# A change to a kernel

A Trainium2 kernel in raw Bass. Each change is traced through the code before it is run; then its result is given, and at the end why.

## The inputs

The reference program's inputs, by name, type and shape:

~~~text
L0_attn_x: float32 [2, 2048, 512]
L0_attn_Wq: float32 [512, 512]
L0_attn_Wkv: float32 [512, 128]
L0_attn_Wk: float32 [128, 512]
L0_attn_Wv: float32 [128, 512]
L0_attn_Wo: float32 [512, 512]
L0_ffn_gate_w: float32 [512, 32]
L0_ffn_w_gate: float32 [32, 512, 352]
L0_ffn_w_up: float32 [32, 512, 352]
L0_ffn_w_down: float32 [32, 352, 512]
L0_ffn_sw_gate: float32 [512, 704]
L0_ffn_sw_up: float32 [512, 704]
L0_ffn_sw_down: float32 [704, 512]
L1_attn_W_in: float32 [512, 1536]
L1_attn_b_in: float32 [1536]
L1_attn_W_out: float32 [512, 512]
L1_attn_b_out: float32 [512]
L1_attn_gamma: float32 [512]
L1_attn_beta: float32 [512]
L1_ffn_router_weight: float32 [8, 512]
L1_ffn_sh_gate: float32 [2048, 512]
L1_ffn_sh_up: float32 [2048, 512]
L1_ffn_sh_down: float32 [512, 2048]
L1_ffn_r_gate: float32 [256, 512]
L1_ffn_r_up: float32 [256, 512]
L1_ffn_r_down: float32 [512, 256]
~~~

## The kernel

This version passes the check below. Parts that the changes do not touch are left out, as marked.

~~~python
from contextlib import ExitStack
import concourse.bass as bass
import numpy as np
from concourse import mybir
ALU = mybir.AluOpType
ACT = mybir.ActivationFunctionType
AX = mybir.AxisListType
F32 = mybir.dt.float32
F32R = mybir.dt.float32r
I32 = mybir.dt.int32
U32 = mybir.dt.uint32
P = 128
D = 512
KC = D // P
B, S = 2, 2048
T = B * S
TILES = T // P
GT = 4
G = GT * P
GROUPS = T // G
# ... lines 21 to 42 left out
NROUTED = 8
# ... lines 44 to 56 left out
def scope(nc, adopted=()):
# ... lines 58 to 63 left out
    def sem(name):
        sems.append(nc.alloc_semaphore(name))
        return sems[-1]
    sb = lambda name, shape, dt=F32: ctx.enter_context(nc.sbuf_tensor(name, shape, dt))
    ps = lambda name, shape, dt=F32: ctx.enter_context(nc.psum_tensor(name, shape, dt))
    return ctx, sb, ps, sem
def f(ap):
    return ap.bitcast(F32)
def mm3(pe, out, lhs, rhs, first, last, **kw):
    pe.matmul(out, lhs[0], rhs[1], start=first, stop=False, **kw)
    pe.matmul(out, lhs[1], rhs[0], start=False, stop=False, **kw)
    return pe.matmul(out, lhs[0], rhs[0], start=False, stop=last, **kw)
class Chain:
    def __init__(self, eng, sem, base=0):
        self.eng, self.sem, self.base, self.n = eng, sem, base, 0
# ... lines 79 to 98 left out
def phase_front(nc, env):
    ctx, sb, ps, sem = scope(nc)
# ... lines 101 to 107 left out
    with ctx:
        x_sb = [sb(f"f_x{i}", [P, GT, D]) for i in range(2)]
        xn = [sb(f"f_xn{i}", [P, GT, D]) for i in range(2)]
        xT = [[sb(f"f_xT{i}{h}", [P, KC, G], F32R) for h in range(2)] for i in range(2)]
# ... lines 112 to 161 left out
        def _(sp):
# ... lines 163 to 168 left out
            def group(g, b, tok, more):
# ... lines 170 to 175 left out
                for h in range(2):
                    sp.dma_start(pick(env.xT_d[h]), f(xT[b][h][:, :, :])).then_inc(st_out[b], 16)
# ... lines 178 to 203 left out
        def _(act):
            for i, (_, dst, c, n) in enumerate(weights):
                act.wait_ge(w_in, 16 * (i + 1))
                act.activation(dst[0][:, :, :], wraw[:, 0:c, 0:n], ACT.Copy).then_inc(w_hi, 1)
# ... lines 208 to 210 left out
            def hi(g, b, more=True):
                act.wait_ge(st_free, g + 1)
                for j in range(ITEMS):
# ... lines 214 to 218 left out
                    act.activation(dest(b, j, 0), psum(b, j), ACT.Copy).then_inc(hi_done, 1)
# ... lines 220 to 226 left out
        def _(dve):
# ... lines 228 to 235 left out
            class Norm:
# ... lines 237 to 243 left out
                def variance(self):
# ... lines 245 to 249 left out
                    dve.tensor_scalar(var[:, :], mv[:, :, 1], EPS, None, ALU.add).then_inc(var_ready, 1)
# ... lines 251 to 268 left out
            def lo(g, b, n=None):
# ... lines 270 to 346 left out
def phase_route(nc, env, place, first_loads, first_built, first_split):
    ctx, sb, ps, sem = scope(nc)
    TE = TILES * E
    with ctx:
# ... lines 351 to 361 left out
        before = sb("r_before", [P, P])
        ones = sb("r_ones", [P, P])
# ... lines 364 to 430 left out
            def do(ins):
                c(ins)
                c.wait()
# ... lines 434 to 501 left out
def phase_attend(nc, env):
    ctx, sb, ps, sem = scope(nc)
# ... lines 504 to 519 left out
    with ctx:
# ... lines 521 to 590 left out
        def first_built(pool):
# ... lines 592 to 600 left out
            pool.wait_ge(k_once, 16 * B * 3)
            for i in range(R):
                persistent_keys(pool, i, 0)
            pool.wait_ge(v_once, 16 * B * 2)
# ... lines 605 to 616 left out
        def first_split(act):
            act.wait_ge(wo_in, 16)
            act.activation(wo[0][:, :, :], wraw[:, :, :], ACT.Copy).then_inc(wo_hi, 1)
# ... lines 620 to 626 left out
        xT = [sb(f"a_xT{i}", [P, 3 * P]) for i in range(2)]
# ... lines 628 to 722 left out
        def _(pe):
            pe.wait_ge(cleared, 6)
            def score(s):
# ... lines 726 to 735 left out
                lo, hi = slots(u)
                pe.matmul(psS[s % SR][:, :].rearrange("p (a k) -> p a k", a=2), qs[u % QR][:, h, :],
                          ks[:, lo:hi + 1:hi - lo, h, :], start=True, stop=True).then_inc(s_full, 1)
# ... lines 739 to 818 left out
        def _(act):
# ... lines 820 to 830 left out
            def copy_out(s):
                u, h = divmod(s, NH)
                p = h // 2
                if h % 2 and p in ON_ACT:
                    slot_free(act, u, p)
                    act.wait_ge(pT_full, u * HH + p + 1)
                    act.activation(pT[(u * HH + p) % TR][:, :], bank(u, p)[:, :], ACT.Copy).then_inc(pT_act, 1)
            def sums_out(u):
# ... lines 839 to 841 left out
                act.activation(xT[u % 2][:, :], bank(u, HH)[:, 0:3 * P], ACT.Copy).then_inc(x_out, 1)
            def inverse_out(u):
# ... lines 844 to 846 left out
                act.activation(rb[:, :, :], psR[:, :, :], ACT.Copy).then_inc(r_ready, 1)
            def out_hi(u):
# ... lines 849 to 851 left out
                act.activation(oT[0][:, :, :], o[:, :, :], ACT.Copy).then_inc(o_hi, 1)
# ... lines 853 to 866 left out
        def _(dve):
# ... lines 868 to 890 left out
            def divide(u):
# ... lines 892 to 895 left out
                dve.tensor_tensor(o[:, :, :], psO[:, :, :], rb[:, :, :], ALU.mult).then_inc(o_ready, 1)
# ... lines 897 to 905 left out
            def find_slots(u, part):
# ... lines 907 to 910 left out
                elif part == 1:
                    dve.wait_ge(found, 3 * u + 1)
                    dve.tensor_tensor(hits[:, :, :], hits[:, :, :], pos[:, u:u + 1, :].to_broadcast([P, TOPK, E]),
                                      ALU.mult).then_inc(found, 1)
                elif part == 2:
                    dve.wait_ge(found, 3 * u + 2)
                    dve.tensor_reduce(slot[:, :], hits[:, :, :], AX.X, ALU.add).then_inc(found, 1)
# ... lines 918 to 921 left out
            dve.tensor_tensor(wo[1][:, :, :], wraw[:, :, :], f(wo[0][:, :, :]), ALU.subtract).then_inc(wo_split, 1)
# ... lines 923 to 940 left out
def phase_experts(nc, env):
    ctx, sb, ps, sem = scope(nc, (env.w0_in,))
    with ctx:
# ... lines 944 to 953 left out
        xT = [sb(f"e_xT{h}", [P, KC, P], F32R) for h in range(2)]
# ... lines 955 to 959 left out
        psX = ps("e_psX", [P, KC, P])
# ... lines 961 to 1016 left out
        def _(pool):
# ... lines 1018 to 1040 left out
            def add(i):
                if not isinstance(i, int) or i:
                    pool.wait_ge(y_out, 16 * i)
                    pool.sem_inc(y_free, 1)
                pool.tensor_copy(to[:, :], env.ids[:, one(i)]).then_inc(to_ready, 1)
                pool.wait_ge(yw_ready, done(i))
                pool.wait_ge(to_ready, i + 1)
                pool.sem_inc(passed, 1)
                pool.indirect_dma_start(env.acc_d, bass.IndirectOffsetOnAxis(ap=to[:, :].bitcast(U32), axis=0),
                                        yw[:, :], None, compute_op=ALU.add).then_inc(y_out, 16)
# ... lines 1051 to 1166 left out
        def _(act):
            def split(e, half, b, start, part):
                if part == 0:
                    act.wait_ge(w_in[b], 64 * (half + 1))
                if part < 2:
                    c = slice(2 * part, 2 * part + 2)
                    act.activation(gu[b][0][:, c, :, :], raw_gu[b][:, c, :, :], ACT.Copy).then_inc(w_hi, 1)
                else:
                    if start is not None:
                        act.wait_ge(y_full, done(start - 1))
                    act.activation(wd[b][0][:, :, :], raw_d[b][:, :, :], ACT.Copy).then_inc(w_hi, 1)
            def hi_h(i):
                act.wait_ge(y_full, done(i - 1))
                act.wait_ge(hT_full, done(i))
                act.activation(hT[0][:, :, :], psH[:, :, :], ACT.Copy).then_inc(hT_hi, 1)
            def weigh(i):
# ... lines 1183 to 1185 left out
                act.activation(yw[:, :], y[:, :], ACT.Copy, scale=ws[:, 0:1]).then_inc(yw_ready, 1)
            def tile(i, b, old, j, part):
                act.wait_ge(gu_full, done(i - 1))
                act.wait_ge(xT_full, done(i))
                act.activation(xT[0][:, :, :], psX[:, :, :], ACT.Copy).then_inc(xT_hi, 1)
# ... lines 1191 to 1204 left out
        def _(dve):
# ... lines 1206 to 1209 left out
            def split(e, half, b, start, part):
# ... lines 1211 to 1217 left out
                if part < 2:
                    c = slice(2 * part, 2 * part + 2)
                    dve.tensor_tensor(gu[b][1][:, c, :, :], raw_gu[b][:, c, :, :], f(gu[b][0][:, c, :, :]),
                                      ALU.subtract)
                else:
                    dve.tensor_tensor(wd[b][1][:, :, :], raw_d[b][:, :, :], f(wd[b][0][:, :, :]), ALU.subtract)\
                       .then_inc(w_split, 1)
            def lo_h(i):
                dve.wait_ge(hT_hi, done(i))
                dve.tensor_tensor(hT[1][:, :, :], psH[:, :, :], f(hT[0][:, :, :]), ALU.subtract).then_inc(hT_split, 1)
# ... lines 1228 to 1231 left out
            def tile(i, b, old, j, part):
                dve.wait_ge(xT_hi, done(i))
                dve.tensor_tensor(xT[1][:, :, :], psX[:, :, :], f(xT[0][:, :, :]), ALU.subtract).then_inc(xT_split, 1)
# ... lines 1235 to 1241 left out
                dve.tensor_tensor(hv[:, :], sg[:, :], psU[:, 0:M], ALU.mult).then_inc(h_ready, 1)
# ... lines 1243 to 1247 left out
def phase_mix(nc, env):
    ctx, sb, ps, sem = scope(nc, (env.x0_in, env.gu0_in))
    NB = SHB
    STEPS = 3 * NB
# ... lines 1252 to 1258 stand in the diff
        wd_raw = [sb(f"b_wd_raw{i}", [P, D]) for i in range(2)]
        gu = [[sb(f"b_gu{i}{h}", [P, 2 * KC * P], F32R) for h in range(2)] for i in range(2)]
        gu_raw = [env.gu_raw0, sb("b_gu_raw1", [P, 2 * KC * P])]
# ... lines 1262 to 1264 left out
        acc, s_in, x1 = (sb("c_" + n, [P, GT, D]) for n in ("acc", "s", "x1"))
        xn = [sb(f"c_xn{i}", [P, D]) for i in range(2)]
        st = sb("c_st", [P, GT, 6])
# ... lines 1268 to 1274 stand in the diff
        kv = [kvb[:, i, :, :] for i in range(2)]
        prod = sb("c_prod", [P, GT, D])
        sqb, rsb = sb("c_sq", [P, 3, D]), sb("c_rs", [P, 3, D])
# ... lines 1278 to 1283 stand in the diff
        gamma, beta, gamma_d = (sb("i_" + n, [P, KC]) for n in ("gamma", "beta", "gamma_d"))
        ones = sb("i_ones", [P, P])
        w = (kvb[:, :, :, :].rearrange("p i a n -> p (i a) n")[:, 0:3, :],
             x1[:, 0:3, :], sqb[:, :, :], rsb[:, :, :])
        tb, tg = acc[:, 0:3, :], s_in[:, 0:3, :]
        brow, bq = prod[0:1, 0:3, :], prod[:, 3, :]
        psG = ps("b_psG", [P, G])
        psU = ps("b_psU", [P, G])
# ... lines 1292 to 1299 stand in the diff
        gu_hi, gu_split, wd_hi, wd_split = sem("b_gu_hi"), sem("b_gu_split"), sem("b_wd_hi"), sem("b_wd_split")
        g_full, u_full, d_done = sem("b_g_full"), sem("b_u_full"), sem("b_d_done")
# ... lines 1302 to 1305 left out
        var2_ready, root2_ready, r2_ready = sem("c_var2"), sem("c_root2"), sem("c_r2")
        xn_ready, x_full, x_hi, x_split = sem("c_xn"), sem("c_x_full"), sem("c_x_hi"), sem("c_x_split")
        xT_out = [sem(f"c_xT_out{i}") for i in range(2)]
        l_full, l_used, k_full, kv_ready = sem("c_l_full"), sem("c_l_used"), sem("c_k_full"), sem("c_kv")
# ... lines 1310 to 1315 stand in the diff
        small_in, made, tb_ready, tg_ready = sem("i_small_in"), sem("i_made"), sem("i_tb"), sem("i_tg")
        f_full, b_out, centred, t_out = sem("i_full"), sem("i_b_out"), sem("i_centred"), sem("i_t_out")
        kept = [sem(f"i_kept{i}") for i in range(2)]
        i_hi, i_split = sem("i_hi"), sem("i_split")
# ... lines 1320 to 1325 left out
        fold_bank = lambda u: psK[:, :] if u % 2 else psX[:, :, :].rearrange("p c k -> p (c k)")
        def wgt(b, h, c, a, k):
            return gu[b][h][:, (2 * c + a) * k:(2 * c + a + 1) * k]
        def steps():
            for it in range(GROUPS + 2):
                for k in range(STEPS):
                    after = [(g, rel) for g, rel in ((it - 1, k), (it - 2, k + STEPS)) if 0 <= g < GROUPS]
                    yield (it if it < GROUPS else None), k, after
        def tile_at(g, rel, first):
            j, rest = divmod(rel - first, 4)
            return GT * g + j if rest == 0 and 0 <= j < GT else None
        @block.sync
        def _(sp):
# ... lines 1339 to 1351 left out
            sp.dma_start(wr_raw[:, :, :], env.router_w.rearrange("(c p) n -> p c n", p=P)).then_inc(wr_in, 16)
            sp.wait_ge(gu_split, 1)
            gu_load(2)
            for g, k, after in steps():
                if g is not None:
# ... lines 1357 to 1370 left out
                    if g == 1 and k == 0:
                        sp.wait_ge(f_full, TURN + KC)
                        sp.wait_ge(i_split, KC)
                        sp.dma_start(x1[:, :, :], groups(env.x)[0]).then_inc(x_in, 16)
                    if k == 3 and g + 1 < GROUPS:
# ... lines 1376 to 1378 left out
                for n, rel in after:
                    if n + 1 < GROUPS and rel == 6:
# ... lines 1381 to 1383 left out
                    if n + 1 < GROUPS and rel == 15:
# ... lines 1385 to 1388 left out
        def _(pool):
            def rotate(t):
                b = t % 2
                pool.wait_ge(trig_in[b], 16 * (t // 2 + 1))
                pool.wait_ge(kv_ready, 2 * t + 2)
                if t:
                    pool.wait_ge(prod_ready, t)
                pool.tensor_tensor(rc[:, :, :], kv[b][:, :, 0:2 * RH],
                                   trig[b][:, 0:1, :].to_broadcast([P, 2, 2 * RH]), ALU.mult).then_inc(rot, 1)
                pairs = kv[b][:, :, 0:2 * RH].rearrange("p a (i o) -> p a i o", o=2)
                sines = trig[b][:, 1:2, :].rearrange("p a (i o) -> p a i o", o=2)
                for o in range(2):
                    pool.tensor_tensor(rs[:, :, :, o], pairs[:, :, :, 1 - o],
                                       sines[:, :, :, o].to_broadcast([P, 2, RH]), ALU.mult).then_inc(rot, 1)
                pool.wait_ge(rot, 4 * t + 3)
# ... lines 1404 to 1410 stand in the diff
                if t + 2 < TILES:
                    pool.dma_start(trig[b][:, :, :], env.trig[t + 2]).then_inc(trig_in[b], 16)
            pool.memset(ones[:, :], 1.0).then_inc(made, 1)
# ... lines 1414 to 1427 left out
            for g, k, after in steps():
                for n, rel in after:
                    if rel == 5:
                        pool.wait_ge(x1_ready, GT * (n + 1))
                        pool.dma_start(groups(env.x1_d)[n], x1[:, :, :]).then_inc(x1_out, 16)
                    if (t := tile_at(n, rel, XS + 1)) is not None:
                        pool.wait_ge(x_split, t + 1)
                        for h in range(2):
                            pool.dma_start(env.xT1_d[h, t], f(xT[t % 2][h][:, :, :])).then_inc(xT_out[t % 2], 16)
                    if (t := tile_at(n, rel, XS + 4)) is not None:
# ... lines 1438 to 1440 left out
            pool.wait_ge(x1_out, 16 * GROUPS)
        @block.tensor
        def _(pe):
            def gate_up(g, m, a):
# ... lines 1445 to 1454 left out
                for c in range(KC):
                    ins = mm3(pe, (psG, psU)[a][0:k, :], [wgt(q % 2, h, c, a, k) for h in range(2)],
                              [x2[g % 2][h][:, c, :] for h in range(2)], c == 0, c == KC - 1)
                ins.then_inc((g_full, u_full)[a], 1)
            def down_of(q):
                g, m = divmod(q, NB)
# ... lines 1461 to 1464 left out
                for j in range(GT):
                    if m == 0 and g:
                        pe.wait_ge(summed, GT * (g - 1) + j + 1)
                    ins = mm3(pe, psY[j][:, :], [h2[q % 2][h][0:k, j * P:(j + 1) * P] for h in range(2)],
                              [wd[h][0:k, m, :] for h in range(2)], m == 0, m == NB - 1)
                ins.then_inc(d_done, 1)
            def turn(t):
                pe.wait_ge(xn_ready, t + 1)
                if t == 0:
# ... lines 1474 to 1509 stand in the diff
                if BIAS <= v < MEAN:
                    pe.wait_ge(b_out, v + 1)
# ... lines 1512 to 1515 left out
                if u < TURN:
# ... lines 1517 to 1522 left out
                    pe.matmul(fold_bank(u), ones[:, :], (tb if u < MEAN else tg)[:, a, :],
# ... lines 1524 to 1526 left out
                pe.wait_ge(centred, KC) if n < KC else pe.wait_ge(b_out, 1)
# ... lines 1528 to 1531 left out
            for g, k, after in steps():
# ... lines 1533 to 1536 left out
                elif k == 2 and g is None and after and after[0] == (GROUPS - 1, 2):
                    down_of(QS - 1)
                if g == 0:
                    for u in FOLD_AT.get(k, ()):
                        fold(u)
                for n, rel in after:
# ... lines 1543 to 1554 stand in the diff
                act.wait_ge(gu_in[q % 2], 16 * (q // 2 + 1))
                if q >= 2:
                    act.wait_ge(u_full, q - 1)
                n = 2 * KC * width(q % NB)
                act.activation(gu[q % 2][0][:, 0:n], gu_raw[q % 2][:, 0:n], ACT.Copy).then_inc(gu_hi, 1)
            def wd_upper(m):
                k = width(m)
                act.wait_ge(wd_in[m % 2], 16 * (m // 2 + 1))
                act.activation(wd[0][0:k, m, :], wd_raw[m % 2][0:k, :], ACT.Copy).then_inc(wd_hi, 1)
# ... lines 1564 to 1569 left out
            def h_upper(q):
# ... lines 1571 to 1574 left out
                act.activation(h2[q % 2][0][0:k, :], hv[q % 2][0:k, :], ACT.Copy).then_inc(h_hi, 1)
# ... lines 1576 to 1579 left out
            def normed(t):
# ... lines 1581 to 1585 left out
                act.activation(xn[t % 2][:, :], x1[:, t % GT, :], ACT.Identity, bias=env.stat[:, t, 1:2],
                               scale=env.stat[:, t, 0:1]).then_inc(xn_ready, 1)
            def x_upper(t):
                act.wait_ge(x_full, t + 1)
                if t >= 2:
                    act.wait_ge(k_full, 2 * t - 2)
                    act.wait_ge(xT_out[t % 2], 32 * (t // 2))
                act.activation(xT[t % 2][0][:, :, :], psX[:, :, :], ACT.Copy).then_inc(x_hi, 1)
            def squares(t):
                act.wait_ge(kv_ready, 2 * t + 2)
                if t:
                    act.wait_ge(sq_ready, t)
                if t % GT == 0 and t >= 2 * GT:
                    act.wait_ge(nn_ready, t // GT - 1)
                for a in range(2):
                    ins = act.activation(sq[:, a, :], kv[t % 2][:, a, :], ACT.Square,
                                         accum_out=n2[t // GT % 2][:, t % GT, a:a + 1])
                ins.then_inc(sq_ready, 1)
            def fold_out(u):
                act.wait_ge(f_full, u + 1)
                if u < MEAN:
                    act.activation(bq if u == 0 else env.bkv[:, u - 1, :], fold_bank(u), ACT.Copy).then_inc(b_out, 1)
                elif u >= TURN:
                    n = u - TURN
                    if n >= 2:
                        act.wait_ge(kept[n % 2], 16 * (n // 2))
# ... lines 1612 to 1623 stand in the diff
                    q = g * NB + m
                    if k % 3 == 0:
                        gate(q)
# ... lines 1627 to 1639 left out
                for n, rel in after:
                    if rel == SUM_AT:
                        gates(n)
                    if rel == 5:
                        act.wait_ge(var_ready, n + 1)
                        act.activation(env.stat[:, GT * n:GT * n + GT, 0], var[:, :], ACT.Sqrt).then_inc(root_ready, 1)
                    if rel == 6:
# ... lines 1647 to 1649 left out
                        act.activation(env.stat[:, GT * n:GT * n + GT, 2], var2[:, :], ACT.Sqrt).then_inc(root2_ready, 1)
                    if rel in (XS + 2, XS + 6):
                        normed(GT * n + 2 + (rel - XS) // 4)
                    if (t := tile_at(n, rel, XS)) is not None:
                        x_upper(t)
                    if (t := tile_at(n, rel, XS + 4)) is not None:
                        squares(t)
                    if rel == 25:
                        act.wait_ge(nn_ready, n + 1)
                        act.activation(rn[n % 2][:, :], nn[n % 2][:, :], ACT.Sqrt).then_inc(nroot_ready, 1)
        @block.vector
        def _(dve):
            c = Chain(dve, step)
            def gu_lower(q):
                dve.wait_ge(gu_hi, q + 1)
                n = 2 * KC * width(q % NB)
                dve.tensor_tensor(gu[q % 2][1][:, 0:n], gu_raw[q % 2][:, 0:n], f(gu[q % 2][0][:, 0:n]), ALU.subtract)\
                   .then_inc(gu_split, 1)
            def wd_lower(m):
                k = width(m)
                dve.wait_ge(wd_hi, m + 1)
                dve.tensor_tensor(wd[1][0:k, m, :], wd_raw[m % 2][0:k, :], f(wd[0][0:k, m, :]), ALU.subtract)\
                   .then_inc(wd_split, 1)
            def product(q):
# ... lines 1674 to 1678 left out
                dve.tensor_tensor(hv[q % 2][0:k, :], sg[q % 2][0:k, :], psU[0:k, :], ALU.mult).then_inc(h_ready, 1)
            def h_lower(q):
                k = width(q % NB)
                dve.wait_ge(h_hi, q + 1)
                dve.tensor_tensor(h2[q % 2][1][0:k, :], hv[q % 2][0:k, :], f(h2[q % 2][0][0:k, :]), ALU.subtract)\
                   .then_inc(h_split, 1)
            def sums(g):
                dve.wait_ge(d_done, NB * (g + 1))
                dve.wait_ge(acc_in, 16 * (g + 1))
                for j in range(GT):
                    dve.tensor_tensor(acc[:, j, :], psY[j][:, :], acc[:, j, :], ALU.add).then_inc(summed, 1)
            def residual(t):
                g, j = divmod(t, GT)
# ... lines 1692 to 1695 left out
                c(dve.tensor_tensor(s_in[:, j, :], s_in[:, j, :], acc[:, j, :], ALU.mult))
                c.wait()
                dve.tensor_tensor(x1[:, j, :], s_in[:, j, :], x1[:, j, :], ALU.add).then_inc(x1_ready, 1)
                dve.wait_ge(x1_ready, t + 1)
                c(dve.bn_stats(st[:, j, :], x1[:, j, :]))
            def variance(g):
# ... lines 1702 to 1705 left out
                dve.tensor_scalar(var[:, :], mv[:, :, 1], EPS, None, ALU.add).then_inc(var_ready, 1)
            def newton(v, r, t):
                c(dve.reciprocal(r, r))
                c.wait()
                c(dve.tensor_tensor(t, r, r, ALU.mult))
                c.wait()
                c(dve.tensor_tensor(t, t, v, ALU.mult))
                c.wait()
                c(dve.tensor_scalar(t, t, -0.5, 1.5, ALU.mult, ALU.add))
                c.wait()
                return dve.tensor_tensor(r, r, t, ALU.mult)
            def deviation(g):
                r, nmr = (env.stat[:, GT * g:GT * g + GT, i] for i in range(2))
# ... lines 1719 to 1721 left out
                dve.scalar_tensor_tensor(nmr, mv[:, :, 0], -1.0, r, ALU.mult, ALU.mult).then_inc(norm_ready, 1)
                c(dve.tensor_tensor(var2[:, :], r, r, ALU.mult))
                c.wait()
                c(dve.tensor_tensor(var2[:, :], var2[:, :], mv[:, :, 1], ALU.mult))
                c.wait()
                dve.tensor_scalar(var2[:, :], var2[:, :], EPS, None, ALU.add).then_inc(var2_ready, 1)
            def deviation2(g):
                dve.wait_ge(root2_ready, g + 1)
                newton(var2[:, :], env.stat[:, GT * g:GT * g + GT, 2], tmp_2[:, :]).then_inc(r2_ready, 1)
            def x_lower(t):
# ... lines 1732 to 1748 stand in the diff
            def over_norms(g):
                dve.wait_ge(nroot_ready, g + 1)
                newton(nn[g % 2][:, :], rn[g % 2][:, :], tmp_n[:, :]).then_inc(rn_ready, 1)
            def weigh(total, factor, k):
                dve.wait_ge(w_in[k], 16)
                rows = w[k]
                if k == 0:
                    return c(dve.tensor_scalar(total, rows, factor[:, k:k + 1], None, ALU.mult))
                c.wait()
                return dve.scalar_tensor_tensor(total, rows, factor[:, k:k + 1], total, ALU.mult, ALU.add)
            def centre(a):
                dve.wait_ge(f_full, MEAN + a + 1)
                for k in range(KC):
                    dve.scalar_tensor_tensor(w[k][:, a, :], w[k][:, a, :], gamma[:, k:k + 1], fold_bank(MEAN + a),
# ... lines 1763 to 1770 stand in the diff
                    c(dve.tensor_scalar(gamma_d[:, :], gamma[:, :], 1.0 / D, None, ALU.mult))
                    c.wait()
                    weigh(tb, beta, 0)
                if 5 <= k <= 8:
# ... lines 1775 to 1782 left out
                    else:
                        c.wait()
                        dve.tensor_tensor(tb[0:1], tb[0:1], brow, ALU.add).then_inc(tb_ready, 1)
# ... lines 1786 to 1789 left out
                    fold_lower(2 * (k - 15) + 1)
            gu_lower(0)
# ... lines 1792 to 1798 stand in the diff
                    q = g * NB + m
                    if k % 3 == 1:
# ... lines 1801 to 1809 left out
                for n, rel in after:
                    if rel == SUM_AT:
                        sums(n)
                    if rel in (3, 4):
                        residual(GT * n + 2 * (rel - 3))
                        residual(GT * n + 2 * (rel - 3) + 1)
                    if rel == 5:
                        variance(n)
                    if rel == 6:
                        deviation(n)
                    if rel == 7:
                        deviation2(n)
# ... lines 1822 to 1829 stand in the diff
                    if rel == 25:
# ... lines 1831 to 1839 stand in the diff
    STEPS = 3 * NB
    QS = GROUPS * NB
    M_AT, C_AT, COMB_AT, A_AT = 12, 24, 26, 30
    with ctx:
# ... lines 1844 to 1860 left out
        a = sb("m_a", [P, B, KC])
        bout = sb("m_bout", [1, D])
        ones = sb("m_ones", [1, P])
# ... lines 1864 to 1882 left out
        scaled, m_hi, xn_used = sem("m_scaled"), sem("m_hi"), sem("d_xn_used")
# ... lines 1884 to 1890 left out
        GB = GROUPS // B
        def steps():
            for it in range(GROUPS + 1):
# ... lines 1894 to 1922 left out
        def _(sp):
# ... lines 1924 to 1941 left out
            sp.dma_start(bout[:, :], env.b_out.unsqueeze(0)).then_inc(bout_in, 16)
# ... lines 1943 to 1978 left out
        def _(pool):
            pool.memset(ones[:, :], 1.0).then_inc(ready, 1)
# ... lines 1981 to 1983 left out
            for j in range(GT):
                pool.wait_ge(out[j], 16 * GROUPS)
        @block.tensor
        def _(pe):
# ... lines 1988 to 2015 left out
            def matrix(u):
                _, b, n = u
                if n == 0:
                    pe.wait_ge(scaled, b + 1)
# ... lines 2020 to 2024 left out
            def bias(u):
# ... lines 2026 to 2031 left out
                pe.matmul(bank(u)[:, :], ones[:, :], bout[:, :], start=False, stop=True).then_inc(p_full, 1)
            def product(u):
                t = u[1]
                g, j = divmod(t, GT)
                if t % (GT * GB) == 0:
                    pe.wait_ge(p_used, number["matrix", g // GB, KC - 1] + 1)
# ... lines 2038 to 2060 left out
        def _(act):
            def gu_upper(q):
# ... lines 2063 to 2065 left out
                act.activation(gu[q % 2][0][:, :, :, :], gu_raw[q % 2][:, :, :, :], ACT.Copy).then_inc(gu_hi, 1)
            def wd_upper(m):
                act.wait_ge(wd_in[m % 2], 16 * (m // 2 + 1))
                act.activation(wd[0][:, m, :], wd_raw[m % 2][:, :], ACT.Copy).then_inc(wd_hi, 1)
# ... lines 2070 to 2074 left out
            def h_upper(q):
# ... lines 2076 to 2078 left out
                act.activation(h2[q % 2][0][:, :], hv[q % 2][:, :], ACT.Copy).then_inc(h_hi, 1)
# ... lines 2080 to 2085 left out
            def normed(t):
# ... lines 2087 to 2090 left out
                act.activation(xn[t % 2][:, :], x1[:, t % GT, :], ACT.Identity, bias=env.stat[:, t, 1:2],
                               scale=env.stat[:, t, 0:1]).then_inc(xn_ready, 1)
# ... lines 2093 to 2095 left out
            for g, k, before in steps():
# ... lines 2097 to 2109 left out
                if (u := use_at(g, k, "matrix")) is not None:
                    _, b, n = u
                    act.wait_ge(p_full, number[u] + 1)
                    if n == 0 and b:
                        act.wait_ge(p_full, number["tile", GT * GB * b - 1] + 1)
                    act.activation(m2[0][:, n, :], bank(u)[:, :], ACT.Copy).then_inc(m_hi, 1)
# ... lines 2116 to 2121 left out
        def _(dve):
            c = Chain(dve, step)
            def do(ins):
                c(ins)
                c.wait()
            def gu_lower(q):
                dve.wait_ge(gu_hi, q + 1)
                dve.tensor_tensor(gu[q % 2][1][:, :, :, :], gu_raw[q % 2][:, :, :, :], f(gu[q % 2][0][:, :, :, :]),
                                  ALU.subtract).then_inc(gu_split, 1)
            def wd_lower(m):
                dve.wait_ge(wd_hi, m + 1)
                dve.tensor_tensor(wd[1][:, m, :], wd_raw[m % 2][:, :], f(wd[0][:, m, :]), ALU.subtract)\
                   .then_inc(wd_split, 1)
            def product(q):
                g, m = divmod(q, NB)
# ... lines 2137 to 2140 left out
                ins = dve.tensor_tensor(hv[q % 2][:, :], sg[q % 2][:, :], psU[:, :], ALU.mult)
                if routed(m):
                    do(ins)
                    dve.wait_ge(cmb_in, 16 * (g + 1))
                    ins = dve.tensor_tensor(hv[q % 2][:, :], hv[q % 2][:, :], cmb[:, :], ALU.mult)
                ins.then_inc(h_ready, 1)
            def h_lower(q):
                dve.wait_ge(h_hi, q + 1)
# ... lines 2149 to 2156 stand in the diff
                    ins = dve.tensor_scalar(aw[:, n, :], aw[:, n, :], a[:, b, n:n + 1], None, ALU.mult)
                ins.then_inc(scaled, 1)
            def choose():
                for t in range(TILES):
                    c(dve.max(v8[:, t, :], env.logits1[:, t, :]))
                c.wait()
                dve.tensor_tensor(e[:, :], v8[:, :, 1], v8[:, :, 0], ALU.subtract).then_inc(diff, 1)
            def combine():
                dve.wait_ge(exped, 1)
                do(dve.tensor_scalar(w0[:, :], e[:, :], 1.0, None, ALU.add))
                do(dve.reciprocal(w0[:, :], w0[:, :]))
                do(dve.tensor_tensor(e[:, :], e[:, :], w0[:, :], ALU.mult))
                dve.tensor_tensor(comb[:, :], e[:, :], w0[:, :], ALU.add).then_inc(combined, 1)
            def projected(u):
# ... lines 2171 to 2175 left out
                dve.scalar_tensor_tensor(res[:, j, :], bank(u)[:, :], env.stat[:, t, 2:3], cb[:, :], ALU.mult, ALU.add)\
# ... lines 2177 to 2179 left out
                dve.tensor_tensor(res[:, j, :], res[:, j, :], xn[t % 2][:, :], ALU.add).then_inc(xn_used, 1)
            def finish(t):
# ... lines 2182 to 2184 left out
                do(dve.tensor_tensor(res[:, j, :], res[:, j, :], y[j % 2][:, :], ALU.mult))
                dve.tensor_tensor(res[:, j, :], res[:, j, :], x1[:, j, :], ALU.add).then_inc(res_ready, 1)
# ... lines 2187 to 2190 left out
            for g, k, before in steps():
# ... lines 2192 to 2204 left out
                if g is not None and g % GB == 0 and k == 10:
                    scale(g // GB)
# ... lines 2207 to 2210 left out
                if (u := use_at(g, k, "matrix")) is not None:
                    dve.wait_ge(m_hi, KC * u[1] + u[2] + 1)
                    dve.tensor_tensor(m2[1][:, u[2], :], bank(u)[:, :], f(m2[0][:, u[2], :]), ALU.subtract)\
# ... lines 2214 to 2222 left out
def program(nc, env):
    dram = lambda name, shape, dt=F32: nc.dram_tensor(name, shape, dt, kind="Internal").ap()
    env.xn_d = dram("xn_d", [T + P, D])
    env.qk_d = dram("qk_d", [2, 2, D, T])
    env.v_d = dram("v_d", [T, NH * HD])
    env.xT_d = dram("xT_d", [2, GROUPS, P, KC, G])
    env.ids_d = dram("ids_d", [MAXT * P, 2])
    env.s_d = dram("s_d", [T, D])
    env.acc_d = dram("acc_d", [T + P, D])
    env.x1_d = dram("x1_d", [T, D])
    env.xT1_d = dram("xT1_d", [2, TILES, P, KC, P])
    env.wqT_d = dram("wqT_d", [P, KC, D + P])
    env.comb_d = dram("comb_d", [TILES, P])
    ctx = ExitStack()
    with ctx:
# ... lines 2238 to 2244 stand in the diff
            env.x0 = [sbe(f"b_x0{h}", [P, KC, G], F32R) for h in range(2)]
            env.gu_raw0 = sbe("b_gu_raw0", [P, 2 * KC * P])
            env.x0_in, env.gu0_in = nc.alloc_semaphore("b_x2_in0"), nc.alloc_semaphore("b_gu_in0")
            with ExitStack() as routed:
                sb0 = lambda name, shape, dt=F32: routed.enter_context(nc.sbuf_tensor(name, shape, dt))
                env.ids = sb0("ids", [P, MAXT], I32)
                env.wslot = sb0("wslot", [P, MAXT])
                env.first = sb0("first", [P, E + 4], I32)
                env.logits = sb0("logits", [P, TILES, E])
                env.slot_i = sb0("slot_i", [P, TILES, TOPK], I32)
                env.wexp = sb0("wexp", [P, TILES, TOPK])
                env.tokid = sb0("tokid", [P, TILES])
                phase_front(nc, env)
                env.raw_gu0 = sb0("e_rawgu0", [P, KC, 2, M])
                env.raw_d0 = sb0("e_rawd0", [P, MC, D])
                env.w0_in = nc.alloc_semaphore("e_w_in0")
                phase_attend(nc, env)
# ... lines 2262 to 2268 stand in the diff
_INS = ["x", "Wq", "Wkv", "Wk", "Wv", "Wo", "gate_w", "w_gate", "w_up", "w_down", "wgu0", "down0", "mask",
        "W_in", "b_in", "W_out", "b_out", "gamma", "beta", "router_w", "wgu1", "down1", "trig"]
def rotation_table():
# ... lines 2272 to 2275 left out
    return np.tile(tab.reshape(BT, P, 2, 2 * RH), (B, 1, 1, 1)).astype(np.float32)
def kernel(**inputs):
# ... lines 2278 to 2300 left out
    for name in ("W_in", "b_in", "W_out", "b_out"):
        laid[name] = a["L1_attn_" + name]
    nc = bacc.Bacc("TRN2", target_bir_lowering=False, num_devices=1)
    env, arrays, aps = Env(), {}, {}
# ... lines 2305 to 2308 left out
    env.out = nc.dram_tensor("out", (T, D), F32, kind="ExternalOutput").ap()
    env.x, env.Wq, env.Wkv, env.Wk, env.Wv, env.Wo = (aps[n] for n in _INS[:6])
    env.gate_w, env.w_gate, env.w_up, env.w_down, env.wgu0, env.down0, env.mask = (aps[n] for n in _INS[6:13])
    env.W_in, env.b_in, env.W_out, env.b_out, env.gamma, env.beta = (aps[n] for n in _INS[13:19])
    env.router_w, env.wgu1, env.down1, env.trig = (aps[n] for n in _INS[19:])
    program(nc, env)
    r = run_bass_kernel_spmd(nc, [arrays], core_ids=[0])
    return r.results[0]["out"].reshape(B, S, D)
~~~

## The check

Each version is built for the chip and then run in the instruction-level simulator with its race detector on. The run must end, and the outputs must be finite and agree with the reference within bounds. A version can fail by a data race, a semaphore race, a deadlock, NaN or inf, wrong values, a read of memory that it has not written, or a refusal by the build. The simulator fills memory that was never written with NaN and refuses most reads of bytes that still belong to an earlier tile.

## Change 1, to the kernel above

~~~diff
--- before.py
+++ after.py
@@ -1252,7 +1252,10 @@
     QS = GROUPS * NB
     XS = 8
     SUM_AT = 2
-    A_AT = 29
+    GB = GROUPS // B
+    ADD_AT = 27
+    A_AT = ADD_AT + GT
+    CW = (2 * D + NROUTED) // 3
     with ctx:
         x2 = [env.x0, [sb(f"b_x1{h}", [P, KC, G], F32R) for h in range(2)]]
         wd = [sb(f"b_wd{h}", [P, NB, D], F32R) for h in range(2)]
@@ -1268,7 +1271,6 @@
         mv = sb("c_mv", [P, GT, 2])
         var, var2, tmp, tmp_2, tmp_n = (sb("c_" + n, [P, GT]) for n in ("var", "var2", "tmp", "tmp_2", "tmp_n"))
         xT = [[sb(f"c_xT{i}{h}", [P, KC, P], F32R) for h in range(2)] for i in range(2)]
-        wr = [sb(f"c_wr{h}", [P, KC, NROUTED], F32R) for h in range(2)]
         wr_raw = sb("c_wr_raw", [P, KC, NROUTED])
         trig = [sb(f"c_trig{i}", [P, 2, 2 * RH]) for i in range(2)]
         kvb = sb("c_kv", [P, 2, 2, D])
@@ -1278,6 +1280,7 @@
         sq = sqb[:, 0:2, :]
         rc = sqb[:, 2, :].rearrange("p (a k) -> p a k", a=2)
         rs = rsb[:, 0, :].rearrange("p (a i o) -> p a i o", a=2, o=2)
+        simacc = rsb[:, 1, :]
         n2 = [sb(f"c_n2{i}", [P, GT, 2]) for i in range(2)]
         nn = [sb(f"c_nn{i}", [P, GT]) for i in range(2)]
         rn = [sb(f"c_rn{i}", [P, GT]) for i in range(2)]
@@ -1292,8 +1295,9 @@
         psY = [ps(f"b_psY{i}", [P, D]) for i in range(GT)]
         psX = ps("c_psX", [P, KC, P])
         psK = ps("c_psK", [P, D])
-        psL = psX[:, 0, 0:NROUTED]
-        psA = psX[:, 0, NROUTED:NROUTED + KC]
+        psXf = psX[:, :, :].rearrange("p c k -> p (c k)")
+        psL = psXf[:, CW - NROUTED:CW]
+        psA = psK[:, 0:KC]
         x2_in = [env.x0_in, sem("b_x2_in1")]
         gu_in = [env.gu0_in, sem("b_gu_in1")]
         wd_in = [sem(f"b_wd_in{i}") for i in range(2)]
@@ -1310,6 +1314,7 @@
         sq_ready, nn_ready, nroot_ready, rn_ready = sem("c_sq"), sem("c_nn"), sem("c_nroot"), sem("c_rn")
         trig_in = [sem(f"c_trig_in{i}") for i in range(2)]
         rot, prod_ready, a_full, a_used = sem("c_rot"), sem("c_prod"), sem("c_a_full"), sem("c_a_used")
+        added = sem("c_added")
         wr_in, wr_hi, wr_split = sem("c_wr_in"), sem("c_wr_hi"), sem("c_wr_split")
         step = sem("c_step")
         w_in = [sem(f"i_w_in{c}") for c in range(KC)]
@@ -1404,7 +1409,7 @@
                 pool.tensor_tensor(rc[:, :, :], rc[:, :, :], rs[:, :, :, :].rearrange("p a i o -> p a (i o)"), ALU.add)\
                     .then_inc(rot, 1)
                 if t >= GT:
-                    pool.wait_ge(a_full, t // GT)
+                    pool.wait_ge(added, t - GT + 1)
                 pool.tensor_tensor(prod[:, t % GT, 2 * RH:D], kv[b][:, 0, 2 * RH:D], kv[b][:, 1, 2 * RH:D], ALU.mult)
                 pool.wait_ge(rot, 4 * t + 4)
                 pool.tensor_tensor(prod[:, t % GT, 0:2 * RH], rc[:, 0, :], rc[:, 1, :], ALU.mult).then_inc(prod_ready, 1)
@@ -1474,36 +1479,32 @@
                     pe.wait_ge(t_out, KC + 1)
                 if t:
                     pe.wait_ge(l_used, t)
-                if t % GT == 1 and t > GT:
-                    pe.wait_ge(a_used, t // GT)
                 for c in range(KC):
                     ins = pe.transpose(psX[:, c, :], xn[t % 2][:, c * P:(c + 1) * P], env.ident[:, :])
                 ins.then_inc(x_full, 1)
-            def router(t):
+            def columns(t, out, a):
+                for c in range(KC):
+                    ins = mm3(pe, out, [xT[t % 2][h][:, c, :] for h in range(2)],
+                              [env.wkv1[h][:, c, a * CW:(a + 1) * CW] for h in range(2)], c == 0, c == KC - 1)
+                return ins
+            def last_keys(t):
                 pe.wait_ge(x_split, t + 1)
                 if t == 0:
                     pe.wait_ge(wr_split, 1)
-                for c in range(KC):
-                    ins = mm3(pe, psL, [xT[t % 2][h][:, c, :] for h in range(2)], [wr[h][:, c, :] for h in range(2)],
-                              c == 0, c == KC - 1)
-                ins.then_inc(l_full, 1)
+                    pe.wait_ge(i_split, KC)
+                columns(t, psXf[:, 0:CW], 2).then_inc(l_full, 1)
             def keys(t, a):
                 if t or a:
                     pe.wait_ge(kv_ready, 2 * t + a)
-                else:
-                    pe.wait_ge(i_split, KC)
+                if t == GT * GB + 1 and a == 0:
+                    pe.wait_ge(a_used, 1)
+                columns(t, psK[:, 0:CW], a).then_inc(k_full, 1)
+            def similar(b):
+                pe.wait_ge(added, GT * GB * (b + 1))
+                pe.wait_ge(kv_ready, 2 * min(GT * GB * (b + 1) + 1, TILES))
                 for c in range(KC):
-                    ins = mm3(pe, psK[:, :], [xT[t % 2][h][:, c, :] for h in range(2)],
-                              [env.wkv1[h][:, c, a, :] for h in range(2)], c == 0, c == KC - 1)
-                ins.then_inc(k_full, 1)
-            def similar(g):
-                pe.wait_ge(prod_ready, GT * (g + 1))
-                pe.wait_ge(rn_ready, g + 1)
-                pe.wait_ge(l_used, min(GT * (g + 1) + 1, TILES))
-                for c in range(KC):
-                    for j in range(GT):
-                        ins = pe.matmul(psA[:, c:c + 1], prod[:, j, c * P:(c + 1) * P], rn[g % 2][:, j:j + 1],
-                                        start=j == 0, stop=j == GT - 1)
+                    ins = pe.matmul(psA[:, c:c + 1], simacc[:, c * P:(c + 1) * P], ones[:, 0:1],
+                                    start=True, stop=True)
                 ins.then_inc(a_full, 1)
             def fold(u):
                 v = u - 2
@@ -1543,12 +1544,12 @@
                     if (t := tile_at(n, rel, XS)) is not None:
                         turn(t)
                     if (t := tile_at(n, rel, XS + 2)) is not None:
-                        router(t)
+                        last_keys(t)
                         keys(t, 0)
                     if (t := tile_at(n, rel, XS + 3)) is not None:
                         keys(t, 1)
-                    if rel == A_AT:
-                        similar(n)
+                    if rel == A_AT and n % GB == GB - 1:
+                        similar(n // GB)
         @block.scalar
         def _(act):
             def gu_upper(q):
@@ -1612,12 +1613,13 @@
                     act.activation(xn[n % 2][:, :], fold_bank(u), ACT.Copy).then_inc(t_out, 1)
             def fold_upper(c):
                 act.wait_ge(centred, 2 * KC + c + 1)
-                act.activation(env.wkv1[0][:, c, :, :], w[c][:, 1:3, :], ACT.Copy).then_inc(i_hi, 1)
+                act.activation(env.wkv1[0][:, c, 0:2 * D].rearrange("p (a n) -> p a n", a=2), w[c][:, 1:3, :], ACT.Copy)\
+                   .then_inc(i_hi, 1)
             gu_upper(0)
             gu_upper(1)
             wd_upper(0)
             act.wait_ge(wr_in, 16)
-            act.activation(wr[0][:, :, :], wr_raw[:, :, :], ACT.Copy).then_inc(wr_hi, 1)
+            act.activation(env.wkv1[0][:, :, 2 * D:3 * CW], wr_raw[:, :, :], ACT.Copy).then_inc(wr_hi, 1)
             for g, k, after in steps():
                 if g is not None:
                     m = k // 3
@@ -1732,17 +1734,37 @@
                 dve.wait_ge(x_hi, t + 1)
                 dve.tensor_tensor(xT[t % 2][1][:, :, :], psX[:, :, :], f(xT[t % 2][0][:, :, :]), ALU.subtract)\
                    .then_inc(x_split, 1)
+            def scaled(t, out, lo, hi):
+                return dve.scalar_tensor_tensor(
+                    kv[t % 2].rearrange("p a n -> p (a n)")[:, lo:hi], out, env.stat[:, t, 2:3],
+                    env.bkv[:, :, :].rearrange("p a n -> p (a n)")[:, lo:hi], ALU.mult, ALU.add)
+            def last_keys(t):
+                dve.wait_ge(l_full, t + 1)
+                if t == 0:
+                    dve.wait_ge(b_out, 3)
+                if t % GT == 0:
+                    dve.wait_ge(r2_ready, t // GT + 1)
+                if t >= 2:
+                    dve.wait_ge(prod_ready, t - 1)
+                    dve.wait_ge(sq_ready, t - 1)
+                dve.tensor_copy(env.logits1[:, t, :], psL)
+                scaled(t, psXf[:, 0:CW - NROUTED], 2 * CW, 2 * D).then_inc(l_used, 1)
             def keys(t, a):
                 dve.wait_ge(k_full, 2 * t + a + 1)
-                if t == a == 0:
-                    dve.wait_ge(b_out, 3)
-                if a == 0 and t % GT == 0:
-                    dve.wait_ge(r2_ready, t // GT + 1)
-                if a == 0 and t >= 2:
-                    dve.wait_ge(prod_ready, t - 1)
-                    dve.wait_ge(sq_ready, t - 1)
-                dve.scalar_tensor_tensor(kv[t % 2][:, a, :], psK[:, :], env.stat[:, t, 2:3], env.bkv[:, a, :],
-                                         ALU.mult, ALU.add).then_inc(kv_ready, 1)
+                scaled(t, psK[:, 0:CW], a * CW, (a + 1) * CW).then_inc(kv_ready, 1)
+            def add(t):
+                g, j = divmod(t, GT)
+                dve.wait_ge(rn_ready, g + 1)
+                dve.wait_ge(prod_ready, t + 1)
+                if t % (GT * GB) == 0:
+                    if t:
+                        dve.wait_ge(a_full, g // GB)
+                    dve.tensor_scalar(simacc[:, :], prod[:, j, :], rn[g % 2][:, j:j + 1], None, ALU.mult)\
+                       .then_inc(added, 1)
+                    return
+                dve.wait_ge(added, t)
+                dve.scalar_tensor_tensor(simacc[:, :], prod[:, j, :], rn[g % 2][:, j:j + 1], simacc[:, :],
+                                         ALU.mult, ALU.add).then_inc(added, 1)
             def norms(g):
                 dve.wait_ge(sq_ready, GT * (g + 1))
                 dve.tensor_tensor(nn[g % 2][:, :], n2[g % 2][:, :, 0], n2[g % 2][:, :, 1], ALU.mult).then_inc(nn_ready, 1)
@@ -1763,8 +1785,8 @@
                                              ALU.mult, ALU.subtract).then_inc(centred, 1)
             def fold_lower(k):
                 dve.wait_ge(i_hi, k + 1)
-                dve.tensor_tensor(env.wkv1[1][:, k, :, :], w[k][:, 1:3, :], f(env.wkv1[0][:, k, :, :]), ALU.subtract)\
-                   .then_inc(i_split, 1)
+                upper, lower = (env.wkv1[h][:, k, 0:2 * D].rearrange("p (a n) -> p a n", a=2) for h in range(2))
+                dve.tensor_tensor(lower, w[k][:, 1:3, :], f(upper), ALU.subtract).then_inc(i_split, 1)
             def fold(k):
                 if k == 4:
                     dve.wait_ge(small_in, 48)
@@ -1792,7 +1814,8 @@
             gu_lower(1)
             wd_lower(0)
             dve.wait_ge(wr_hi, 1)
-            dve.tensor_tensor(wr[1][:, :, :], wr_raw[:, :, :], f(wr[0][:, :, :]), ALU.subtract).then_inc(wr_split, 1)
+            dve.tensor_tensor(env.wkv1[1][:, :, 2 * D:3 * CW], wr_raw[:, :, :], f(env.wkv1[0][:, :, 2 * D:3 * CW]),
+                              ALU.subtract).then_inc(wr_split, 1)
             for g, k, after in steps():
                 if g is not None:
                     m = k // 3
@@ -1822,8 +1845,7 @@
                     if (t := tile_at(n, rel, XS)) is not None:
                         x_lower(t)
                     if (t := tile_at(n, rel, XS + 2)) is not None:
-                        dve.wait_ge(l_full, t + 1)
-                        dve.tensor_copy(env.logits1[:, t, :], psL).then_inc(l_used, 1)
+                        last_keys(t)
                         keys(t, 0)
                     if (t := tile_at(n, rel, XS + 3)) is not None:
                         keys(t, 1)
@@ -1831,9 +1853,11 @@
                         norms(n)
                     if rel == 26:
                         over_norms(n)
-                    if rel == A_AT:
-                        dve.wait_ge(a_full, n + 1)
-                        dve.tensor_copy(env.aparts[:, n, :], psA).then_inc(a_used, 1)
+                    if ADD_AT <= rel < ADD_AT + GT:
+                        add(GT * n + rel - ADD_AT)
+                    if rel == A_AT and n % GB == GB - 1:
+                        dve.wait_ge(a_full, n // GB + 1)
+                        dve.tensor_copy(env.aparts[:, n // GB, :], psA).then_inc(a_used, 1)
 def phase_last(nc, env):
     ctx, sb, ps, sem = scope(nc)
     NB = FB
@@ -2149,8 +2173,7 @@
                 dve.tensor_tensor(h2[q % 2][1][:, :], hv[q % 2][:, :], f(h2[q % 2][0][:, :]), ALU.subtract)\
                    .then_inc(h_split, 1)
             def similarity():
-                do(dve.tensor_reduce(a[:, :, :], env.aparts[:, :, :].rearrange("p (b t) k -> p b k t", b=B), AX.X, ALU.add))
-                do(dve.tensor_scalar(a[:, :, :], a[:, :, :], 0.5, 0.5, ALU.mult, ALU.add))
+                do(dve.tensor_scalar(a[:, :, :], env.aparts[:, :, :], 0.5, 0.5, ALU.mult, ALU.add))
             def scale(b):
                 dve.wait_ge(aw_in, 16 * (b + 1))
                 for n in range(KC):
@@ -2238,7 +2261,7 @@
         sb = lambda name, shape, dt=F32: ctx.enter_context(nc.sbuf_tensor(name, shape, dt))
         env.ident = sb("ident", [P, P])
         env.stat = sb("stat", [P, TILES, 3])
-        env.aparts = sb("aparts", [P, GROUPS, KC])
+        env.aparts = sb("aparts", [P, B, KC])
         env.logits1 = sb("logits1", [P, TILES, NROUTED])
         with ExitStack() as early:
             sbe = lambda name, shape, dt=F32: early.enter_context(nc.sbuf_tensor(name, shape, dt))
@@ -2262,7 +2285,7 @@
                 phase_experts(nc, env)
             with ExitStack() as similar:
                 sb0 = lambda name, shape, dt=F32: similar.enter_context(nc.sbuf_tensor(name, shape, dt))
-                env.wkv1 = [sb0(f"wkv1{h}", [P, KC, 2, D], F32R) for h in range(2)]
+                env.wkv1 = [sb0(f"wkv1{h}", [P, KC, 2 * D + NROUTED], F32R) for h in range(2)]
                 env.bkv = sb0("bkv", [P, 2, D])
                 phase_mix(nc, env)
         phase_last(nc, env)
~~~

### Trace

1. Hunks in order.
- Constants: `GB = GROUPS // B` = 4, `ADD_AT` = 27, `A_AT` = 31, `CW` = (1024+8)/3 = 344.
- `wr` pair removed; `simacc = rsb[:, 1, :]` added.
- `psL` becomes columns 336:344 of flat psX; `psA` moves from psX to `psK[:, 0:4]`.
- New semaphore `added`.
- Pool `rotate`: the prod wait moves from `a_full` to `added`.
- PE: `turn` loses its `a_used` wait; `router` becomes `last_keys`; `keys` takes 344 columns; `similar` runs once per batch.
- ACT: `fold_upper` and the router upper half write slices of `wkv1`.
- DVE: `scaled`, `last_keys`, `keys`, `add`, `fold_lower`, the router lower half and the aparts copy.
- phase_last: the reduce is dropped. `aparts` is [P,B,KC]; `wkv1` is [P,KC,1032].

2. Column arithmetic. Thirds are 0:344, 344:688 and 688:1032. Of the last, 688:1024 are 336 key/value columns and 1024:1032 the 8 router columns, which land at psX 336:344 = `CW - NROUTED:CW`. `scaled(t, psXf[:, 0:CW - NROUTED], 2 * CW, 2 * D)` has 336 on both sides. `kv[t % 2].rearrange("p a n -> p (a n)")` merges two adjacent rows of 512, so 344:688 may cross the middle at 512. bkv flattens the same way. Widths agree.

3. Writers of wkv1. Columns 0:1024 come from `fold_upper`/`fold_lower` per chunk, reported by `i_split`; 1024:1032 come from the two router splits, reported by `wr_split`. The first reader is `last_keys(0)`, which waits `wr_split, 1` and `i_split, KC`. `keys(0, 0)` drops its own `i_split` wait, but PE runs it right after `last_keys(0)`. The slices are F32R outputs of ACT and DVE, and `f(upper)` only reinterprets equal-sized elements. Closed.

4. Space. wkv1 grows by 2·4·8·4 = 256 bytes; the removed wr pair was 256 bytes. aparts shrinks from 128 to 32 bytes. simacc aliases existing bytes. No growth.

5. simacc's former owner. `w[3]` is all of rsb, so row 1 holds folded weights first. ACT reads it in `fold_upper(3)` and raises `i_hi`; DVE `fold_lower(3)` waits on that, during group 0. PE mean folds were waited on in `centre` through `f_full`. `add(0)` comes later on DVE, behind `prod_ready, 1`, which follows kv_ready, keys and `i_split, KC`. Pool's `rs` is row 0 only: rc is 512 = 2·2RH, so RH = 128 and rs takes 512 elements. No overlap.

6. STEPS is needed, and SHB is left out. The old code fixes it: similar at rel 29 waited for the next group's router at rel 10, so 29 − STEPS ≥ 10; and the next group's turn at rel 12 waited `a_used`, so 29 − STEPS < 12 (the newer group goes first within a step). STEPS is a multiple of 3, hence 18. Rel reaches 35, so 31 is visited.

7. Can `similar(0)` deadlock? It waits `added` ≥ 16 and kv_ready ≥ 2·min(17, 32) = 34. It stands at n=3, rel 31, which is n=4, rel 13. By then PE has issued keys(16,0) at rel 10, keys(16,1) at rel 11 and turn(17) at rel 12. DVE has passed keys(16,1), x_lower(17) (served by turn(17)), and add(15) at rel 30, i.e. n=4 rel 12. So both counts are reachable. DVE then waits `a_full` 1 and raises `a_used` 1. PE's keys(17,0) at rel 14 is the next psK writer and waits for it. For b=1, n=7: kv_ready ≥ 64, which is exactly all 32 tiles, and `added` 32. The loop reaches it at it=9, k=13. Closed.

8. psK hazards. keys(t,a) waits kv_ready 2t+a, meaning the previous third was read. similar waits for all 34, then `a_used` protects the DVE copy. The fold uses of psK precede turn(0), which waits `t_out, KC + 1`. In similar each column is `start=True, stop=True`. By the Trainium skill's PSUM page a start clears written bits across the bank but not data, so the four finished columns keep their values.

9. psX hazards. last_keys(t) writes 0:344 after `x_split` t+1; DVE's read follows `x_hi`, so ACT's read is over as well. DVE then copies psL and scales the remainder with `l_used`. The copy has no increment of its own, but it precedes the incrementing instruction on the same engine; the Trainium skill's PSUM page calls VectorE's queue strict FIFO. turn(t+1) waits `l_used`. psA is no longer in this bank, so turn's dropped `a_used` wait guards nothing.

10. Is kv complete when kv_ready reaches 2t+2? The last third is written by last_keys(t), ahead of keys(t,0) and keys(t,1) on DVE, and those carry the counted increments. Overwriting tile t−2 is guarded by `prod_ready, t - 1` and `sq_ready, t - 1`, now in last_keys, the earliest writer. The r2_ready and `b_out, 3` waits moved there also. xT reuse: ACT waits k_full 2t−2, raised by keys(t−2,1), which comes after last_keys on PE. Closed.

11. prod and `added`. rotate(4) waits 1, i.e. add(0) has read slot 0. rotate(16) waits 13, add(12), at n=3 rel 27 = n=4 rel 9, before Pool's rel 12. rotate(19) waits 16. DVE's last_keys(17) at rel 14 needs prod_ready 16, rotate(15), which needs only added 12. No cycle.

12. add chain. add(0) initialises simacc; add(1) waits `added` 1, so the same-engine read-after-write is fenced. add(16) waits `a_full` 1 before overwriting what PE read; add(17) waits 17. The operand rn is ready through `rn_ready, g + 1`, from over_norms at rel 26. ACT rewrites rn[g%2] for g+2 behind `nn_ready`; by then DVE has waited for group g's last add, directly in add(4g+4), or at t=16 through a_full, which required added 16. Each semaphore has one incrementing engine. Closed.

13. Values. The old form summed prodᵀ·rn over tiles in PSUM, then over four groups in phase_last. The new one sums prod·rn over 16 tiles per partition, then multiplies by ones across partitions. 16 tiles are 2048 tokens = S, so each aparts row is one batch. The 0.5·x + 0.5 step has shapes [P,B,KC] on both sides. `ones` is memset to 1.0 and already read by the folds. Its operands are fp32 in SBUF, output 128×1 in PSUM: legal.

14. Weighing. No fault survives. The riskiest access is similar writing psK between keys(16,1) and keys(17,0); it is closed by `pe.wait_ge(kv_ready, 2 * min(GT * GB * (b + 1) + 1, TILES))` before it and `pe.wait_ge(a_used, 1)` after it. The remaining doubt lies in unprinted lines that might use the moved names. The forecast is a pass.

Verdict before the run: it passes the check (chance of passing: 85 in 100).

### Result

The version passed the check. It also gave the right result on a Trainium2 chip.

## Why change 1 passed

A near version deadlocked:

~~~text
DeadlockException: Deadlock detected!
simulate(): machine quiescent with 43 timeline(s) still parked — deadlock:
  core 0 I-15826: parked on SemWait { wait: SyncWait { sync_type: semaphore, id: 107, ant_name: Some("b_gu_split"), wait_mode: sem_ge_imm, wait_value: Some(37), wait_reg: None }, receive_overhead_ns: 0 }
  core 0 I-16168: parked on SemWait { wait: SyncWait { sync_type: semaphore, id: 139, ant_name: Some("c_kv"), wait_mode: sem_ge_imm, wait_value: Some(36), wait_reg: None }, receive_overhead_ns: 8 }
[cut]
~~~

From that version to this one:

~~~diff
--- before.py
+++ after.py
@@ -1298,5 +1298,5 @@
         psXf = psX[:, :, :].rearrange("p c k -> p (c k)")
         psL = psXf[:, CW - NROUTED:CW]
-        psA = psX[:, 0, 0:KC]
+        psA = psK[:, 0:KC]
         x2_in = [env.x0_in, sem("b_x2_in1")]
         gu_in = [env.gu0_in, sem("b_gu_in1")]
@@ -1480,6 +1480,4 @@
                 if t:
                     pe.wait_ge(l_used, t)
-                if t == GT * GB + 2:
-                    pe.wait_ge(a_used, 1)
                 for c in range(KC):
                     ins = pe.transpose(psX[:, c, :], xn[t % 2][:, c * P:(c + 1) * P], env.ident[:, :])
@@ -1499,8 +1497,10 @@
                 if t or a:
                     pe.wait_ge(kv_ready, 2 * t + a)
+                if t == GT * GB + 1 and a == 0:
+                    pe.wait_ge(a_used, 1)
                 columns(t, psK[:, 0:CW], a).then_inc(k_full, 1)
             def similar(b):
                 pe.wait_ge(added, GT * GB * (b + 1))
-                pe.wait_ge(l_used, min(GT * GB * (b + 1) + 2, TILES))
+                pe.wait_ge(kv_ready, 2 * min(GT * GB * (b + 1) + 1, TILES))
                 for c in range(KC):
                     ins = pe.matmul(psA[:, c:c + 1], simacc[:, c * P:(c + 1) * P], ones[:, 0:1],
~~~

The tightest place is `similar(0)`. It stands at rel 31 of group 3, which is rel 13 of group 4 when `STEPS` is 18. By then PE has issued `keys(16, 0)`, `keys(16, 1)` and `turn(17)`, but `last_keys(17)` only comes at rel 14. The wait `pe.wait_ge(kv_ready, 2 * min(GT * GB * (b + 1) + 1, TILES))` asks for 34, the count after tile 16, so work already issued can meet it. Then `pe.wait_ge(a_used, 1)` keeps `keys(17, 0)` off `psK` until DVE has copied `psA`.

The near version kept `psA` in `psX` and asked for `l_used` of `min(GT * GB * (b + 1) + 2, TILES)`, that is 18. The eighteenth increment follows `last_keys(17)`, which stands later in PE's own program, so PE waits for itself. The message fits: `c_kv` parked at 36 is `2 * t + 2` for tile 17, the count that `keys(17, 1)` would complete. The parked `b_gu_split` wait for 37 is likely a knock-on. The printed part does not name PE's own wait, so that link is likely rather than shown.

The rule comes from the code: a wait on one engine must not need an increment that depends on a later instruction of that same engine.

The trace in hindsight. The forecast was right. Step 7 decided it: it counted 34 for `kv_ready` and placed `similar(0)` before `keys(17,0)`, the same position at which the near version's count of 18 for `l_used` cannot be met. Step 8 closed the `psK` overwrite through `a_used`, and step 6's derivation of 18 for `STEPS` recounts correctly. 

Step 8's order of the folds and step 11's place of `rotate` at rel 12 rested partly on left-out lines. The pass settles those doubts for the simulator, and the given chip run returned the right result.

To carry over. When a result is moved to another PSUM bank or a step is re-timed in a software-pipelined loop, check for each wait count which instruction of the waiting engine must already have been issued to reach it. Check also that the bank's next writer waits for the copy out.
